# A change to a kernel

A Trainium2 kernel in raw Bass. Each change is traced through the code before it is run; then its result is given, and at the end why.

## The inputs

From the reference program:

~~~python
kernel_name = 'mk_metaformer_d2_conv_nchw256_r4_5c0ffc'
~~~

The reference program's inputs, by name, type and shape:

~~~text
x: float32 [4, 64, 56, 56]
L0_conv_conv1_w: float32 [16, 64]
L0_conv_bn_gamma: float32 [16]
L0_conv_bn_beta: float32 [16]
L0_conv_bn_mean: float32 [16]
L0_conv_bn_var: float32 [16]
L0_conv_conv2_w: float32 [196, 16]
L0_conv_conv2_b: float32 [196]
L0_ffn_gate_w: float32 [64, 16]
L0_ffn_gate_b: float32 [16]
L0_ffn_w1: float32 [16, 64, 128]
L0_ffn_w2: float32 [16, 64, 128]
L0_ffn_w3: float32 [16, 128, 64]
L1_conv_S1s: float32 [48, 64, 3, 3]
L1_conv_S2s: float32 [6, 72, 64]
L1_conv_U1s: float32 [6, 8, 64]
L1_conv_U2s: float32 [432, 64, 3, 3]
L1_conv_bias: float32 [64]
L1_ffn_U_i: float32 [64, 64]
L1_ffn_V_i: float32 [64, 64]
L1_ffn_b_i: float32 [64]
L1_ffn_U_f: float32 [64, 64]
L1_ffn_V_f: float32 [64, 64]
L1_ffn_b_f: float32 [64]
L1_ffn_U_c: float32 [64, 64]
L1_ffn_V_c: float32 [64, 64]
L1_ffn_b_c: float32 [64]
L1_ffn_U_o: float32 [64, 64]
L1_ffn_V_o: float32 [64, 64]
L1_ffn_b_o: float32 [64]
~~~

## The kernel

This version passes the check below. Parts that the changes do not touch are left out, as marked.

~~~python
import concourse.bass as bass
from concourse import mybir
from collections import namedtuple
from contextlib import ExitStack
F32 = mybir.dt.float32
F16 = mybir.dt.float16
I32 = mybir.dt.int32
U32 = mybir.dt.uint32
ACT = mybir.ActivationFunctionType
ALU = mybir.AluOpType
AX = mybir.AxisListType
B, C, H, W = 4, 64, 56, 56
Q = B // 2
TOK = Q * W
K7, PAD7 = 7, 3
G, GC, CR = 4, 16, 16
E, HID = 16, 128
TERMS, RANK = 6, 8
LR = TERMS * RANK
LK = 108
NK = TERMS * RANK * 9 // LK
HALF = W // 2
LN_C_EPS, LN_T_EPS, BN_EPS = 1e-6, 1e-5, 1e-5
GSCALE, WSCALE, XSCALE = 0.5, 64.0, 2.0 ** -3
O_MAX = 1.0 - 2.0 ** -24
HSCALE = 2.0 ** -14
GRID = 1.5 * 2.0 ** 13
CMHALF, CONE, CZERO, CHALF = range(4)
LEAD = 4
LAG = 6
XN_ROWS = PAD7 + H + LEAD
N3_TOP = 5
N3_ROWS = N3_TOP + H + 3
X_ROWS = H + LEAD + 1
FIRST = LEAD + 4
EG = 2
NG = E // EG
NT = K7
Places = namedtuple("Places", """MEAN MEAN_ORDER XC SQ VAR VE RSB RSC CONV1 RELU RED H1 SI H2 DB VV DBS HD W3 TAPA PA TAPD PROD CONV
LOGIT LG MAX IDX NM TANH PW GAT IXF DM DT DP DPLO DUPX X4 DUP XS OUT3 OUT2 PRE0 COPY RSE""")
def main_places():
    s = [12 + 5 * k for k in range(NG)]
    return Places(
        MEAN=(0, 1), MEAN_ORDER=(0, 1), XC=(1, 2), SQ=3, VAR=(4, 5), VE=6, RSB=(10, 11), RSC=12,
        CONV1=2, RELU=(4, 5), RED=7,
        H1=s, SI=[t + 1 for t in s], H2=[t + 1 for t in s], DB=[t + 2 for t in s], VV=[(t + 2, t + 3) for t in s],
        DBS=[t + 4 for t in s[:-1]] + [s[-1] + 3], HD=[],
        W3=[(t + 8, t + 9) for t in s[:-1]] + [(s[-1] + 5, s[-1] + 6)],
        TAPA=[t + 3 for t in s[:NT]], PA=[], TAPD=[(t + 4, t + 5) for t in s[:NT]], PROD=[(t + 4, t + 5) for t in s[:NT]],
        CONV=[2, 6, 7, 14, 19, 24, 29, 34, 39],
        LOGIT=16, LG=18, MAX=23, IDX=28, NM=24, TANH=27, PW=29,
        GAT=0, IXF=3, DM=((4, 5), (6, 8)), DT=(8, 9), DP=10, DPLO=11, DUPX=44, X4=47, DUP=54, XS=55, OUT3=54, OUT2=53,
        PRE0={51: (0, 1, 2), 52: (3, 4), 53: (5, 6), 54: (7, 8)}, COPY=None, RSE=None)
def head_places():
    s = [12 + 5 * k for k in range(NG)]
    return Places(
        MEAN=(2, 6), MEAN_ORDER=(1, 0), XC=(4, 7), SQ=8, VAR=(15, 15), VE=16, RSB=(27, 27), RSC=28,
        CONV1=0, RELU=(1, 1), RED=2,
        H1=[3] + [t + 2 for t in s[:-1]], SI=[4] + [t + 3 for t in s[:-1]], H2=[7] + [t + 3 for t in s[:-1]],
        DB=s, VV=[(t + 1, t + 1) for t in s], DBS=[], HD=[t + 3 for t in s],
        W3=[(t + 5, t + 5) for t in s],
        TAPA=[5] + [t + 4 for t in s[:NT - 1]], PA=[6] + s[1:NT], TAPD=[(t + 1, t + 1) for t in s[:NT]],
        PROD=[(t + 2, t + 2) for t in s[:NT]],
        CONV=[13, 15, 20, 25, 30, 35, 42, 45, 48],
        LOGIT=41, LG=46, MAX=47, IDX=49, NM=48, TANH=50, PW=51,
        GAT=0, IXF=0, DM=((0, 0), (0, 0)), DT=(1, 1), DP=2, DPLO=3, DUPX=50, X4=51, DUP=53, XS=54, OUT3=54, OUT2=54,
        PRE0={55: tuple(range(9))}, COPY=5, RSE=23)
OUT_FREE_AT = (13, 48)
PRODUCTS = 3 + 2 * 3
PRE1_AT = {3: (0, 1, 2, 3, 4), 6: (5, 6, 7, 8)}
SLOT = (2, 0, 1)
MAIN, HEAD = main_places(), head_places()
COMPOSE_AT = ({19: 4, 24: 4, 29: 4, 34: 4, 39: 4, 44: 4}, {14: 4, 19: 4, 24: 4, 29: 4, 34: 4, 39: 1})
SEL_AT, WMHI_AT, W3S_AT, RECHI_AT, RECNEG_AT = (29, 30), (29, 30), 31, 33, 52
CONST_AT, IDUP_AT, SELZ_AT = 30, 35, 40
WMLO_AT, WC_AT = (33, 38, 43, 48), (45, 51)
def build_program(nc, x, conv1_w, bn_gamma, bn_beta, bn_mean, bn_var, conv2_w, conv2_b, gate_w, gate_b,
                  w1, w2, w3, S1s, S2s, U1s, U2s, conv_bias, U_i, V_i, b_i, U_c, V_c, b_c, U_o, V_o, b_o, out):
    with ExitStack() as ctx:
        def sb(name, shape, dt=F32):
            return ctx.enter_context(nc.sbuf_tensor(name, shape, dt))
        def pb(name):
            return ctx.enter_context(nc.psum_tensor(name, [128, 512], F32))
        def sem(name):
            return ctx.enter_context(nc.semaphore(name))
        X = sb("X", [128, X_ROWS, Q, W])
        XN = sb("XN", [128, XN_ROWS, Q, W + 2 * PAD7])
        N3 = sb("N3", [128, N3_ROWS, Q, W + 2])
        SL = sb("SL", [128, 4, Q, W])
        XC = sb("XC", [128, 4, Q, W])
        SQ = sb("SQ", [128, 4, Q, W])
        VE = sb("VE", [TOK, 4, 2])
        RS_Y = sb("RS_Y", [TOK, 4, 2])
        RSE = sb("RSE", [TOK, 4, 2, C])
        RSB = sb("RSB", [128, 4, Q, W])
        CST = sb("CST", [128, 4])
        XN2 = sb("XN2", [128, TOK])
        XN4 = sb("XN4", [128, TOK])
        XD2 = sb("XD2", [128, 2, TOK], F16)
        XD4 = sb("XD4", [128, 2, TOK], F16)
        X4S = sb("X4S", [128, 2 * TOK], F16)
        RES2A = sb("RES2A", [128, Q, W])
        RES2 = sb("RES2", [128, Q, W])
        RES3A = sb("RES3A", [128, Q, W])
        RES3 = sb("RES3", [128, Q, W])
        RES4A = sb("RES4A", [128, Q, W])
        RES4 = sb("RES4", [128, Q, W])
        W1C = sb("W1C", [128, 3, 2, CR])
        REP = sb("REP", [33, 128])
        W2T = sb("W2T", [33, G * K7 * K7])
        BNV = sb("BNV", [CR, 4])
        BNT = sb("BNT", [CR, 4])
        BNS = sb("BNS", [CR, 2])
        BN = sb("BN", [96, 2])
        PM3 = sb("PM3", [96, 3, 2])
        PM = sb("PM", [128, 2])
        MHI = sb("MHI", [128, 1])
        MLO = sb("MLO", [128, 1])
# ... lines 119 to 122 left out
        WT = sb("WT", [128, K7 * K7, 2, G, GC], F16)
        RED = sb("RED", [128, TOK], F16)
        ACC = sb("ACC", [128, 4 * TOK])
        PD = sb("PD", [128, 4 * TOK])
        PA = sb("PA", [128, 3 * TOK])
        STG = sb("STG", [128, 2, E, HID])
        WM = sb("WM", [128, 2, 2, E, HID], F16)
        W3 = sb("W3", [128, E, C])
        GW = sb("GW", [128, 2, E])
        GB = sb("GB", [1, 2, E])
        GBB = sb("GBB", [TOK, 2, E])
        SEL = sb("SEL", [128, 2, E, HID], F16)
        DP = sb("DP", [128, TOK], F16)
        DH = sb("DH", [2 * E, TOK], F16)
        XS = sb("XS", [128, 2 * TOK], F16)
        LG = sb("LG", [TOK, 2, E])
        MX = sb("MX", [TOK, 2, 8])
        NMX = sb("NMX", [TOK, 2])
        IX = sb("IX", [TOK, 2, 8], U32)
        IXF = sb("IXF", [TOK, 2, 8])
        PT = sb("PT", [TOK, 2])
        PW = sb("PW", [TOK, 2, 2])
        DM = sb("DM", [TOK, 2, 2, E])
        IOTI = sb("IOTI", [TOK, E], I32)
        IOT = sb("IOT", [TOK, E])
        SI = sb("SI", [128, EG * 2 * TOK])
        VV = sb("VV", [128, EG * 2 * TOK])
        DBS = sb("DBS", [128, EG * 2 * TOK])
        HD = sb("HD", [128, 2, EG, 2, TOK])
# ... lines 152 to 155 left out
        WC = sb("WC", [128, 9, 128])
        CB = sb("CB", [128, 1])
        UF = sb("UF", [128, 3, C])
        UH = sb("UH", [128, 3, C], F16)
        UL = sb("UL", [128, 3, C], F16)
        UX = sb("UX", [128, 2, 3, 2, C], F16)
        BF = sb("BF", [33, 3, C])
        BH = sb("BH", [33, 3, C], F16)
        BX = sb("BX", [128, 3, 2, C], F16)
        ONEH = sb("ONEH", [128, TOK], F16)
        VF = sb("VF", [128, 3, C])
        VH = sb("VH", [128, 3, C], F16)
        VW = sb("VW", [128, 3, 2, C], F16)
        VB = sb("VB", [128, 3, 2, C], F16)
        ONE = sb("ONE", [1, TOK])
        HIST = sb("HIST", [128, W, B])
        G6 = sb("G6", [128, B, 6])
        O5 = sb("O5", [128, B, 5])
        HR = sb("HR", [128, B], F16)
        H5 = sb("H5", [128, B, 5], F16)
        OUT = sb("OUT", [128, Q, W])
        ID = sb("ID", [128, 128])
        IDUP = sb("IDUP", [128, 2, 2, 128], F16)
        MEAN = sb("MEAN", [128, 128])
        MEAN2 = sb("MEAN2", [128, 2])
        GATES = [pb(f"GATES{k}") for k in range(2)]
        CT = pb("CT")
        TAPB = pb("TAPB")
        H1B = pb("H1B")
        H2B = pb("H2B")
        DB = pb("DB")
        YB = pb("YB")
        ADD3 = CT[:, 0:12].rearrange("z (b k) -> z b k", k=3)
        CELL = CT[:, 16:28].rearrange("z (b k) -> z b k", k=3)
        TC5 = CT[:, 32:52].rearrange("z (b k) -> z b k", k=5)
        gates = [g[:, 0:HALF * B * 3].rearrange("z (k b t) -> z t b k", b=B, k=3) for g in GATES]
        REDF = TAPB[64:96, TOK:2 * TOK]
        YE, YC = YB[:, 0:TOK], YB[:, TOK:2 * TOK]
        LOGITS = YB[0:TOK, 2 * TOK:2 * TOK + 2 * E]
        DT = TAPB[0:2 * E, 0:TOK]
        X4D = GATES[0][:, 0:2 * TOK]
        def means(lstm):
            return ((H1B, H2B) if lstm else GATES)
        def variance(lstm):
            return H2B[0:TOK, 0:8] if lstm else CT[0:TOK, 128:136]
        def spread(lstm):
            return DB if lstm else GATES[1]
        def logits(lstm):
            return LOGITS if lstm else CT[0:TOK, 144:144 + 2 * E]
        def last_taps(lstm, k):
            return TAPB if lstm or k == 0 else GATES[0]
        def dispatch(lstm):
            return DT if lstm else YB[0:2 * E, 256:256 + TOK]
        def sems(names):
            return [sem(n) for n in names.split()]
# ... lines 211 to 214 left out
        (mean_done, xc_done, sq_done, var_done, ve_done, rs_step, rsb_done, rsc_done, xn_done, xn4_done, xd_step, cp_ready, cp_step) = \
            norm_sems = sems(
            "mean_done xc_done sq_done var_done ve_done rs_step rsb_done rsc_done xn_done xn4_done xd_step cp_ready cp_step")
        (conv1_done, relu_done, redlo_done, tapa_done, cpa_done, pa_done, tapd_done, prod_done, acc_step, slot1_done) = inv_sems = sems(
            "conv1_done relu_done redlo_done tapa_done cpa_done pa_done tapd_done prod_done acc_step slot1_done")
        (logit_done, gat_ready, gat_step, nm_done, tanh_done, pw_done, ixf_done, dm_done, dT_done, dp_step, dup_done,
         xs_done) = gate_sems = sems(
            "logit_done gat_ready gat_step nm_done tanh_done pw_done ixf_done dm_done dT_done dp_step dup_done "
            "xs_done")
        (h1_done, si_done, h2_done, v_done, db_done, dbs_done, hd_done, hd7_done, w3_done) = expert_sems = sems(
            "h1_done si_done h2_done v_done db_done dbs_done hd_done hd7_done w3_done")
# ... lines 226 to 232 left out
        E_SKIP, C_SKIP = 2, 4
# ... lines 234 to 237 left out
        N_X = 2 * Q
# ... lines 239 to 242 left out
        def col(v):
            return v.rearrange("(a b) -> a b", b=1)
        def row(v):
            return v.rearrange("(a b) -> a b", a=1)
        halves = [slice(64 * p, 64 * p + 64) for p in range(2)]
        REC_SCALES = ((slice(0, 1), GSCALE), (slice(1, 3), 0.5 * GSCALE))
        def x_loads(a, b):
            return [(X[64 * p:64 * p + 64, a:b, q, :], x_dram[p, :, q, a:b, :]) for p in range(2) for q in range(Q)]
# ... lines 251 to 292 left out
        def rows(engine, a, b):
            return nc.Fori(a, b, engines=bass.OrderedEngineSet([engine.engine]), hint_back_edge=True,
                           head_slot={engine.engine: 0})
        def const(k, like):
            shape = list(like.shape)
            c = CST[0:shape[0], k:k + 1]
            for _ in range(len(shape) - 2):
                c = c.unsqueeze(1)
            return c.broadcast_to(shape)
        def window(row_j, i, j0, n):
            a = XN[:, row_j + i, :, j0:j0 + W]
            return bass.AP(a.tensor, a.offset, [a.ap[0], [1, n], a.ap[1], a.ap[2]])
        RSN = 3
        CPN = 4
        XDN = 4
        ACN = 2 * NT + 1
        GAT = 3
        def rsqrt_spread(pool, done, base):
            pool.tensor_tensor(RS_Y[:, :, :], VE[:, :, :], const(CMHALF, VE[:, :, :]), ALU.pow).then_inc(done, 1)
            pool.wait_ge(done, base + 1)
            for k in range(2):
                pool.tensor_tensor(RSE[:, 2 * k:2 * k + 2], RS_Y[:, 2 * k:2 * k + 2].unsqueeze(3).broadcast_to([TOK, 2, 2, C]),
                                   const(CONE, RSE[:, 2 * k:2 * k + 2]), ALU.mult).then_inc(done, 1)
        def out_half(pool, j, half):
            r = j - LAG
            ws = slice(half * HALF, (half + 1) * HALF)
            pool.wait_ge(h_done, 1 + r * W + (half + 1) * HALF)
            pool.wait_ge(ostored, 16 + 32 * r)
            for p in range(2):
                h = HIST[64 * p:64 * p + 64, ws, :].rearrange("z w (q p) -> z p q w", p=2)[:, p]
                pool.tensor_tensor(OUT[64 * p:64 * p + 64, :, ws], h,
                                   CST[64 * p:64 * p + 64, CHALF:CHALF + 1].unsqueeze(1).broadcast_to([64, Q, HALF]),
                                   ALU.mult).then_inc(ocopy_done, 1)
            pool.wait_ge(ocopy_done, 1 + 4 * r + 2 * half + 2)
            pool.tensor_tensor(OUT[:, :, ws], OUT[:, :, ws], RES4[:, :, ws], ALU.add).then_inc(oadd_done, 1)
        def acc(k):
            return 2 * k - 1 if k else 0
        def accumulate(pool, j, k):
            a = 1 + ACN * j + acc(k)
            pool.wait_ge(pa_done, 1 + NT * j + k + 1)
            if k == 0:
                pool.wait_ge(prod_done, 1 + 2 * NT * j + 2)
            else:
                pool.wait_ge(acc_step, a)
            pool.tensor_tensor(ACC[:, 0:3 * TOK], ACC[:, 0:3 * TOK], PA[:, :], ALU.add).then_inc(acc_step, 1)
            if k:
                pool.wait_ge(prod_done, 1 + 2 * NT * j + 2 * k + 2)
                pool.wait_ge(acc_step, a + 1)
                pool.tensor_tensor(ACC[:, :], ACC[:, :], PD[:, :], ALU.add).then_inc(acc_step, 1)
        def slot1(pool, j):
            n = 1 + ACN * j + 2 * NT - 1
            pool.wait_ge(acc_step, n)
            pool.tensor_tensor(ACC[:, 0:2 * TOK], ACC[:, 0:2 * TOK], ACC[:, 2 * TOK:4 * TOK], ALU.add).then_inc(acc_step, 1)
            pool.wait_ge(acc_step, n + 1)
            pool.tensor_tensor(ACC[:, 0:TOK], ACC[:, 0:TOK], ACC[:, TOK:2 * TOK], ALU.add).then_inc(acc_step, 1)
            pool.wait_ge(acc_step, n + 2)
            pool.wait_ge(cp_step, 1 + CPN * j + 4)
            pool.tensor_tensor(SL[:, 1], ACC[:, 0:TOK].rearrange("z (q w) -> z q w", q=Q), X[:, j, :, :],
                               ALU.add).then_inc(slot1_done, 1)
        def pool_head_row(pool, j):
            pre = j >= C_SKIP
# ... lines 354 to 357 left out
            pool.wait_ge(rs_step, 1 + RSN * j)
            pool.tensor_tensor(RS_Y[:, :, :], VE[:, :, :], const(CMHALF, VE[:, :, :]), ALU.pow).then_inc(rs_step, 1)
            accumulate(pool, j, 2)
            pool.tensor_copy(SL[:, 0], X[:, j + (LEAD + 1), :, :])
# ... lines 362 to 364 left out
            pool.wait_ge(dupx_done, 1 + j)
            pool.tensor_tensor(XN[:, j + (LEAD + PAD7), :, PAD7:PAD7 + W], XC[:, 0], RSB[:, 0], ALU.mult)
            if j >= 2:
                pool.tensor_tensor(N3[:, j + (N3_TOP - 3), :, 1:1 + W], XC[:, 2], RSB[:, 2], ALU.mult)
            pool.tensor_tensor(XN2[:, :].rearrange("z (q w) -> z q w", q=Q), XC[:, 1], RSB[:, 1], ALU.mult).then_inc(xn_done, 1)
            if pre:
                pool.tensor_tensor(XN4[:, :].rearrange("z (q w) -> z q w", q=Q), XC[:, 3], RSB[:, 3], ALU.mult).then_inc(xn4_done, 1)
            else:
                pool.sem_inc(xn4_done, 1)
# ... lines 374 to 384 left out
            for k, (xd, xn) in enumerate(digits):
                pool.tensor_tensor(xd[:, 0].rearrange("z (q w) -> z q w", q=Q), XC[:, 2 * k + 1], RSB[:, 2 * k + 1],
                                   ALU.mult).then_inc(xd_step, 1)
            if not pre:
                pool.sem_inc(xd_step, 1)
            accumulate(pool, j, 5)
# ... lines 391 to 393 left out
            for xd, xn in digits:
                pool.tensor_tensor(xd[:, 1], xn[:, :], xd[:, 0], ALU.subtract).then_inc(xd_step, 1)
            if not pre:
                pool.sem_inc(xd_step, 1)
            accumulate(pool, j, 6)
            slot1(pool, j)
        def pool_row(pool, j, involution):
# ... lines 401 to 407 left out
            if involution:
                pool.tensor_tensor(XN[:, j + (LEAD + PAD7), :, PAD7:PAD7 + W], XC[:, 0], RSB[:, 0], ALU.mult)
            pool.tensor_tensor(XN2[:, :].rearrange("z (q w) -> z q w", q=Q), XC[:, 1], RSB[:, 1], ALU.mult)
            pool.tensor_tensor(N3[:, j + (N3_TOP - 3), :, 1:1 + W], XC[:, 2], RSB[:, 2], ALU.mult).then_inc(xn_done, 1)
            pool.tensor_tensor(XN4[:, :].rearrange("z (q w) -> z q w", q=Q), XC[:, 3], RSB[:, 3], ALU.mult).then_inc(xn4_done, 1)
            x = 1 + XDN * j
            for k, (xd, xn) in enumerate(((XD2, XN2), (XD4, XN4))):
                s = 2 * k + 1
                pool.tensor_tensor(xd[:, 0].rearrange("z (q w) -> z q w", q=Q), XC[:, s], RSB[:, s], ALU.mult).then_inc(xd_step, 1)
            pool.wait_ge(slot2_done, 1 + j)
            pool.wait_ge(slot3_done, 1 + j)
# ... lines 419 to 438 left out
            for k in range(NG):
                if involution and k < NT:
                    pool.wait_ge(cpa_done, 1 + NT * j + k + 1)
                    pool.tensor_tensor(PA[:, :].rearrange("z (k q w) -> z k q w", k=3, q=Q),
                                       PA[:, :].rearrange("z (k q w) -> z k q w", k=3, q=Q), window(j, k, 4, 3),
                                       ALU.mult).then_inc(pa_done, 1)
                pool.wait_ge(v_done, 1 + 2 * NG * j + 2 * k + (2 if k < NG - 1 else 1))
                pool.wait_ge(dbs_done, 1 + NG * j + k + 1)
                pool.wait_ge(w3_done, NG * j + k)
                if k < NG - 1:
                    pool.tensor_tensor(HD[:, k % 2].rearrange("z e p n -> z (e p n)"), VV[:, :], DBS[:, :],
                                       ALU.mult).then_inc(hd_done, 1)
                else:
                    for m, done in enumerate((hd7_done, hd_done)):
                        s = slice(2 * TOK * m, 2 * TOK * (m + 1))
                        if m:
                            pool.wait_ge(v_done, 1 + 2 * NG * j + 2 * k + 2)
                        pool.tensor_tensor(HD[:, k % 2, m].rearrange("z p n -> z (p n)"), VV[:, s], DBS[:, s],
                                           ALU.mult).then_inc(done, 1)
                if involution and k < NT:
# ... lines 459 to 466 left out
            else:
                pool.wait_ge(cp_step, 1 + CPN * j + 4)
                pool.tensor_tensor(SL[:, 1], CST[:, CZERO:CZERO + 1].unsqueeze(1).broadcast_to([128, Q, W]),
                                   CST[:, CZERO:CZERO + 1].unsqueeze(1).broadcast_to([128, Q, W]), ALU.mult).then_inc(slot1_done, 1)
            pool.wait_ge(slot1_done, 1 + j + 1)
            out_half(pool, j, 1)
        @block.gpsimd
        def _(pool):
# ... lines 475 to 514 left out
            for i in range(LEAD):
                pool.tensor_tensor(XN[:, i + PAD7, :, PAD7:PAD7 + W], XC[:, i], RSB[:, i], ALU.mult).then_inc(lead_xn, 1)
            for j in range(LAG):
                if j == 2:
# ... lines 519 to 524 left out
        def act_fill(act, j, t, involution, lstm, experts, pre):
            P = MAIN if lstm else HEAD
            if t == P.SQ:
                act.wait_ge(xc_done, 1 + 2 * j + 2)
                act.activation(SQ[:, :, :, :], XC[:, :, :, :], ACT.Square).then_inc(sq_done, 1)
            if t == P.VE:
                act.wait_ge(var_done, 1 + j + 1)
                act.wait_ge(rs_step, 1 + RSN * j)
                vb = variance(lstm).rearrange("z (s p) -> z s p", s=4)
                for k, eps in ((0, LN_C_EPS), (1, LN_T_EPS)):
                    act.activation(VE[:, k:4:2], vb[:, k:4:2], ACT.Copy, bias=eps).then_inc(ve_done, 1)
            if t == P.COPY:
                act.wait_ge(slot1_done, 1 + j)
                act.wait_ge(slot2_done, 1 + j)
                act.wait_ge(slot3_done, 1 + j)
# ... lines 540 to 546 left out
            if t == P.RSE:
                act.wait_ge(rs_step, 1 + RSN * j + 1)
                for k in range(2):
                    act.activation(RSE[:, 2 * k:2 * k + 2], RS_Y[:, 2 * k:2 * k + 2].unsqueeze(3).broadcast_to([TOK, 2, 2, C]),
                                   ACT.Copy).then_inc(rs_step, 1)
            if t == P.RSC:
                act.wait_ge(rsb_done, 1 + j + 1)
                act.wait_ge(xn4_done, 1 + j)
                act.activation(RSB[:, :, :, :].rearrange("z s q w -> z (s q w)"), spread(lstm)[:, 0:4 * TOK], ACT.Copy)\
                    .then_inc(rsc_done, 1)
            if involution:
# ... lines 558 to 562 left out
                if t == P.RELU[1]:
                    act.activation(REDF, TAPB[64:96, 0:TOK], ACT.Relu, scale=BN[64:96, 0:1], bias=BN[64:96, 1:2])\
                        .then_inc(relu_done, 1)
                if lstm and t in P.TAPA:
                    k = P.TAPA.index(t)
                    act.wait_ge(tapa_done, 1 + NT * j + k + 1)
                    act.wait_ge(acc_step, 1 + ACN * j + (acc(k - 1) + 1 if k else 0))
                    act.activation(PA[:, :], TAPB[:, 0:3 * TOK], ACT.Copy).then_inc(cpa_done, 1)
            if t == P.NM:
                act.wait_ge(gat_step, 1 + GAT * j + 2)
# ... lines 573 to 586 left out
            if t == P.XS:
                act.wait_ge(dup_done, 1 + j + 1)
                act.activation(XS[:, :], H1B[:, 0:2 * TOK], ACT.Copy).then_inc(xs_done, 1)
            if pre and t == P.X4:
                act.wait_ge(dupx_done, 1 + j + 1)
                act.activation(X4S[:, :], X4D[:, :], ACT.Copy, scale=XSCALE).then_inc(x4_done, 1)
            if experts and t in P.SI:
# ... lines 594 to 596 left out
                act.activation(SI[:, :], H1B[:, 0:EG * 2 * TOK], ACT.Silu, scale=1 / WSCALE).then_inc(si_done, 1)
            if experts and lstm and t in P.DBS:
                k = P.DBS.index(t)
                act.wait_ge(db_done, 1 + NG * j + k + 1)
                act.wait_ge(hd_done, 1 + NG * j + k)
                act.activation(DBS[:, :], DB[:, 0:EG * 2 * TOK], ACT.Copy).then_inc(dbs_done, 1)
        def act_registers(act, j, t, involution):
            P = MAIN
            n = (j - LAG) * W + t
            act.to_reg(1 + n + 1)
            if t < W - 1:
                act.to_reg(1 + n + 2)
            if t == P.SQ:
                act.to_reg(1 + 2 * j + 2)
            if t == P.VE:
                act.to_reg(1 + j + 1)
                act.to_reg(1 + RSN * j)
            if t in (P.RSC, P.DP, P.NM, P.TANH, P.PW, P.XS, P.X4):
                act.to_reg(1 + j + 1)
            if involution:
                if t == P.RELU[0]:
                    act.to_reg(1 + j + 1)
                if t in P.TAPA:
                    k = P.TAPA.index(t)
                    act.to_reg(1 + NT * j + k + 1)
                    act.to_reg(1 + ACN * j + (acc(k - 1) + 1 if k else 0))
            if t == P.NM:
                act.to_reg(1 + GAT * j + 2)
            if t in P.SI:
                k = P.SI.index(t)
                act.to_reg(1 + NG * j + k + 1)
                act.to_reg(1 + 2 * NG * j + 2 * k)
            if t in P.DBS:
                k = P.DBS.index(t)
                act.to_reg(1 + NG * j + k + 1)
                act.to_reg(1 + NG * j + k)
# ... lines 633 to 680 left out
        def _(act):
            for dst, src in x_loads(0, FIRST):
                act.dma_start(dst, src).then_inc(ld_x, 16)
            act.wait_ge(set_pool, 4)
            act.activation(PT[:, 0:1], CST[0:TOK, CZERO:CZERO + 1], ACT.Copy)
            act.wait_ge(lead_xc, 1)
            act.activation(SQ[:, :, :, :], XC[:, :, :, :], ACT.Square).then_inc(lead_sq, 1)
            act.wait_ge(lead_var, 1)
            act.activation(VE[:, :, :], H2B[0:TOK, 0:8].rearrange("z (s p) -> z s p", s=4), ACT.Copy, bias=LN_C_EPS)\
                .then_inc(lead_ve, 1)
            act.wait_ge(w2m_set, 1)
            for g in range(1, G):
                last = act.activation(WT[:, :, 1, g, :], W2M[:, 1, g, :].unsqueeze(2).broadcast_to([128, K7 * K7, GC]), ACT.Copy)
            last.then_inc(wt_set, 1)
            act.wait_ge(lead_rsb, 1)
            act.activation(RSB[:, :, :, :].rearrange("z s q w -> z (s q w)"), DB[:, 0:4 * TOK], ACT.Copy).then_inc(lead_rsc, 2)
            act.wait_ge(set_dve, 3)
            for j in range(LAG):
                act_head_row(act, j)
            with rows(act, LAG, H) as j:
                act_row(act, j, True, True, True, True)
            with rows(act, H, H + LAG) as j:
                act_row(act, j, False, True, True, True)
        def dve_fill(dve, j, t, involution, lstm, experts, pre):
            P = MAIN if lstm else HEAD
            for n, k in enumerate(P.MEAN_ORDER):
                if t == P.XC[n]:
                    s = slice(2 * k, 2 * k + 2)
                    dve.wait_ge(mean_done, 1 + 2 * j + n + 1)
                    dve.tensor_tensor(XC[:, s].rearrange("z s q w -> z (s q w)"), SL[:, s].rearrange("z s q w -> z (s q w)"),
                                      means(lstm)[k][:, 0:2 * TOK], ALU.subtract).then_inc(xc_done, 1)
            if involution and t == P.RED:
                dve.wait_ge(relu_done, 1 + 2 * j + 2)
                dve.scalar_tensor_tensor(out=RED[64:96, :], in0=REDF, scalar=1.0, in1=RED[64:96, :], op0=ALU.mult, op1=ALU.subtract)\
                    .then_inc(redlo_done, 1)
            if t in P.PA:
                k = P.PA.index(t)
                dve.wait_ge(tapa_done, 1 + NT * j + k + 1)
                dve.wait_ge(acc_step, 1 + ACN * j + (acc(k - 1) + 1 if k else 0))
                dve.tensor_tensor(PA[:, :].rearrange("z (k q w) -> z k q w", k=3, q=Q),
                                  last_taps(lstm, k)[:, 0:3 * TOK].rearrange("z (k q w) -> z k q w", k=3, q=Q), window(j, k, 4, 3),
                                  ALU.mult).then_inc(pa_done, 1)
            if experts:
                for h in range(2):
                    if t in [v[h] for v in P.VV]:
                        k = [v[h] for v in P.VV].index(t)
                        s = slice(2 * TOK * h, 2 * TOK * (h + 1))
                        if h == 0:
                            dve.wait_ge(db_done, 1 + NG * j + k + 1)
                        dve.tensor_tensor(VV[:, s], SI[:, s], H2B[:, s], ALU.mult).then_inc(v_done, 1)
            if involution:
                for h in range(2):
                    if t in [v[h] for v in P.PROD]:
                        k = [v[h] for v in P.PROD].index(t)
                        s = slice(2 * TOK * h, 2 * TOK * (h + 1))
                        if not lstm and h == 0:
                            dve.wait_ge(acc_step, 1 + ACN * j + (acc(k - 1) + 2 if k > 1 else 0))
                        dve.wait_ge(tapd_done, 1 + 2 * NT * j + 2 * k + (h + 1 if lstm else 2))
                        dve.tensor_tensor((PD if k else ACC)[:, s].rearrange("z (k q w) -> z k q w", k=2, q=Q),
                                          TAPB[:, s].rearrange("z (k q w) -> z k q w", k=2, q=Q), window(j, k, 2 * h, 2),
                                          ALU.mult).then_inc(prod_done, 1)
            if experts and t in P.HD:
                k = P.HD.index(t)
                dve.wait_ge(v_done, 1 + 2 * NG * j + 2 * k + 2)
                dve.wait_ge(w3_done, NG * j + k)
                if k < NG - 1:
                    dve.tensor_tensor(HD[:, k % 2].rearrange("z e p n -> z (e p n)"), VV[:, :], DB[:, 0:EG * 2 * TOK],
                                      ALU.mult).then_inc(hd_done, 1)
                else:
                    for m, done in enumerate((hd7_done, hd_done)):
                        s = slice(2 * TOK * m, 2 * TOK * (m + 1))
                        dve.tensor_tensor(HD[:, k % 2, m].rearrange("z p n -> z (p n)"), VV[:, s], DB[:, s],
                                          ALU.mult).then_inc(done, 1)
            gating(dve, j, t, P, lstm)
            if t == P.DPLO:
                dve.wait_ge(dp_step, 1 + 3 * j + 2)
                dve.tensor_tensor(DP[32:64, :], dispatch(lstm), DH[:, :], ALU.subtract).then_inc(dp_step, 1)
            if lstm and t == OUT_FREE_AT[0]:
                dve.wait_ge(ocopy_done, 1 + 4 * (j - LAG))
                dve.sem_inc(gat_ready, 1)
            if lstm and t == OUT_FREE_AT[1]:
                dve.wait_ge(ocopy_done, 1 + 4 * (j - LAG) + 2)
                dve.sem_inc(gat_ready, 1)
            if pre and t == P.OUT3:
                dve.wait_ge(w3_done, 1 + NG * (j + 1))
                dve.scalar_tensor_tensor(out=SL[:, 3], in0=YC.rearrange("z (q w) -> z q w", q=Q), scalar=CB[:, 0:1],
                                         in1=RES3[:, :, :], op0=ALU.add, op1=ALU.add).then_inc(slot3_done, 1)
            if t == P.OUT2:
                if experts:
                    dve.wait_ge(w3_done, 1 + NG * (j + 1))
                    dve.tensor_tensor(SL[:, 2], RES2[:, :, :], YE.rearrange("z (q w) -> z q w", q=Q), ALU.add)\
                        .then_inc(slot2_done, 1)
                else:
                    dve.wait_ge(cp_step, 1 + CPN * j + 4)
                    dve.tensor_copy(SL[:, 2], RES2[:, :, :]).then_inc(slot2_done, 1)
        def gating(dve, j, t, P, lstm):
            a = 1 + GAT * j
            if t == P.GAT:
                dve.wait_ge(pw_done, 1 + 2 * j)
                dve.wait_ge(dT_done, 1 + j)
                dve.wait_ge(gat_step, a)
                dve.sem_inc(gat_ready, 1)
            if t == P.IXF:
                dve.tensor_copy(IXF[:, :, 0:2], IX[:, :, 0:2]).then_inc(ixf_done, 1)
            for p in range(2):
                for m in range(2):
                    if t == P.DM[p][m]:
                        if p == 0 and m == 0:
                            dve.wait_ge(ixf_done, 1 + j + 1)
                        last = dve.tensor_scalar(DM[:, m, p, :], IOT[:, :], IXF[:, p, m:m + 1], PW[:, p, m:m + 1],
                                                 ALU.is_equal, ALU.mult)
                        if p == 1:
                            last.then_inc(dm_done, 1)
            if t == P.LG:
# ... lines 795 to 810 left out
        def fill_registers(dve, j, t, involution, lstm, experts):
            P = MAIN if lstm else HEAD
            if not lstm:
                return
            if t < W - 1:
# ... lines 816 to 818 left out
            if t == P.GAT:
                dve.to_reg(1 + 2 * j)
                dve.to_reg(1 + j)
                dve.to_reg(1 + GAT * j)
            for n, k in enumerate(P.MEAN_ORDER):
                if t == P.XC[n]:
                    dve.to_reg(1 + 2 * j + n + 1)
            if t == P.DM[0][0] or t == P.LG:
# ... lines 827 to 842 left out
            for k in range(NG):
                if experts and t == P.VV[k][0]:
                    dve.to_reg(1 + NG * j + k + 1)
                if involution and k < NT and t in P.PROD[k]:
                    h = P.PROD[k].index(t)
                    dve.to_reg(1 + 2 * NT * j + 2 * k + h + 1)
                    dve.lower_ap(window(j, k, 2 * h, 2))
        def h_times_c(dve, t):
            dve.scalar_tensor_tensor(out=ADD3[:, :, 2], in0=HIST[:, t, :], scalar=0.5, in1=CELL[:, :, 2],
                                     op0=ALU.mult, op1=ALU.mult).then_inc(step_in, 1)
# ... lines 853 to 885 left out
        def link(dve, ins):
            steps[0] += 1
            ins.then_inc(setup_step, 1)
            dve.wait_ge(setup_step, steps[0])
        def dve_head_row(dve, j):
            for t in range(W):
# ... lines 892 to 912 left out
                if j == 1 and t in WC_AT:
                    h = halves[WC_AT.index(t)]
                    dve.wait_ge(wc_set, 1)
                    dve.tensor_scalar(WC[h, 0:8, h], DB[0:64, 0:8 * C].rearrange("z (k c) -> z k c", k=8),
                                      1.0 / (2 * TERMS), None, ALU.mult)
                    dve.tensor_scalar(WC[h, 8, h], H2B[0:64, 0:C], 1.0 / (2 * TERMS), None, ALU.mult).then_inc(h_set, 1)
        @block.vector
        def _(dve):
            link(dve, dve.memset(MEAN[:, :], 0.0))
            link(dve, dve.memset(MEAN[0:64, 0:64], 1.0 / C))
            link(dve, dve.memset(MEAN[64:128, 64:128], 1.0 / C))
            link(dve, dve.memset(MEAN2[:, :], 0.0))
            for p in range(2):
# ... lines 926 to 930 left out
            dve.wait_ge(lead_mean, 1)
            dve.tensor_tensor(XC[:, :, :, :], X[:, 0:LEAD], H1B[:, 0:4 * TOK].rearrange("z (s q w) -> z s q w", s=4, q=Q),
                              ALU.subtract).then_inc(lead_xc, 1)
            for tile_, v in ((REP, 0.0), (PM, 1.0), (MHI, 0.0), (MLO, 0.0), (RED, 1.0), (ONE, 1.0), (DP, 0.0), (XS, 0.0)):
# ... lines 935 to 981 left out
        def prefill(pe, c, k):
            if k < 3:
                return pe.matmul(GATES[c][:, SLOT[k] * TOK:(SLOT[k] + 1) * TOK], BX[:, k].rearrange("z m c -> z (m c)"),
                                 ONEH[:, :], start=(k == 0), stop=False, skip_group_check=True)
            d, g = divmod(k - 3, 3)
            xs = X4S[:, :].rearrange("z (p q w) -> z p q w", p=2, q=Q)[:, :, :, c * HALF:(c + 1) * HALF]
            return pe.matmul(GATES[c][:, SLOT[g] * TOK:(SLOT[g] + 1) * TOK].rearrange("z (q p t) -> z p q t", q=Q, p=2),
                             UX[:, d, g].rearrange("z m c -> z (m c)"), xs, start=False, stop=False, skip_group_check=True)
        def variances(pe, bank, a, b):
            for k in range(a, b):
                last = pe.matmul(bank[:, 2 * k:2 * k + 2], SQ[:, k].rearrange("z q w -> z (q w)"), MEAN2[:, :],
                                 start=True, stop=True, skip_group_check=True)
            return last
        def spread_rs(pe, bank, a, b):
            for k in range(a, b):
                last = pe.matmul(bank[:, k * TOK:(k + 1) * TOK], RSE[:, k].rearrange("z p c -> z (p c)"),
                                 ID[0:TOK, 0:TOK], start=True, stop=True, skip_group_check=True)
            return last
        def taps(pe, bank, i, j0, a, b):
            for m in range(a, b):
                last = pe.matmul(bank[:, m * TOK:(m + 1) * TOK], WT[:, i * K7 + j0 + m].rearrange("z p g c -> z (p g c)"),
                                 RED[:, :], start=(m == 0), stop=True, skip_group_check=True)
            return last
        def expert_in(pe, bank, which, k):
            for m in range(EG):
                for part in range(2):
                    last = pe.matmul(bank[:, m * 2 * TOK:(m + 1) * 2 * TOK], WM[:, which, part, EG * k + m, :], XS[:, :],
                                     start=(m == 0 and part == 0), stop=(part == 1), skip_group_check=True)
            return last
        def expert_out(pe, k, m, first):
            for p in range(2):
                last = pe.matmul(YE[64 * p:64 * p + 64, :], W3[:, EG * k + m, :], HD[:, k % 2, m, p, :],
                                 start=first, stop=(k == NG - 1 and m == EG - 1), skip_group_check=True)
            return last
        def duplicate(pe, bank, xd):
            for p in range(2):
                for d in range(2):
                    last = pe.matmul(bank[:, p * TOK:(p + 1) * TOK], IDUP[:, d, p, :], xd[:, d, :],
                                     start=(p == 0 and d == 0), stop=(d == 1), skip_group_check=True)
            return last
        def pe_fill(pe, j, t, involution, lstm, experts, pre):
            P = MAIN if lstm else HEAD
            for n, k in enumerate(P.MEAN_ORDER):
                if t == P.MEAN[n]:
                    if n == 0:
                        pe.wait_ge(xs_done, 1 + j)
                        if not lstm:
                            pe.wait_ge(xn4_done, 1 + j)
                            pe.wait_ge(sq_done, 1 + j)
                    if k == 0 and not lstm:
                        pe.wait_ge(slot1_done, 1 + j)
                        pe.wait_ge(x4_done, 1 + j)
                    if k == 1:
                        pe.wait_ge(slot2_done, 1 + j)
                        pe.wait_ge(slot3_done, 1 + j)
                    pe.matmul(means(lstm)[k][:, 0:2 * TOK], MEAN[:, :], SL[:, 2 * k:2 * k + 2].rearrange("z s q w -> z (s q w)"),
                              start=True, stop=True, skip_group_check=True).then_inc(mean_done, 1)
            if involution:
                if t == P.CONV1:
                    pe.wait_ge(prod_done, 1 + 2 * NT * j)
                    if not lstm:
                        pe.wait_ge(pa_done, 1 + NT * j)
                    pe.matmul(TAPB[0:96, 0:TOK], W1C[:, :, :, :].rearrange("z r p o -> z (r p o)"),
                              XN[:, j + PAD7, :, PAD7:PAD7 + W], start=True, stop=True).then_inc(conv1_done, 1)
                if t in P.TAPA:
                    k = P.TAPA.index(t)
                    if k == 0:
                        pe.wait_ge(redlo_done, 1 + j + 1)
                        if lstm:
                            pe.wait_ge(dp_step, 1 + 3 * j + 3)
                    elif lstm:
                        pe.wait_ge(prod_done, 1 + 2 * NT * j + 2 * k)
                    else:
                        pe.wait_ge(pa_done, 1 + NT * j + k)
                        if k == 1:
                            pe.wait_ge(xc_done, 1 + 2 * j + 2)
                    taps(pe, last_taps(lstm, k), k, 4, 0, 3).then_inc(tapa_done, 1)
                if t in [v[0] for v in P.TAPD]:
                    k = [v[0] for v in P.TAPD].index(t)
                    if lstm:
                        pe.wait_ge(cpa_done, 1 + NT * j + k + 1)
                        if k > 1:
                            pe.wait_ge(acc_step, 1 + ACN * j + acc(k - 1) + 2)
                    elif k == 0:
                        pe.wait_ge(pa_done, 1 + NT * j + 1)
                    else:
                        pe.wait_ge(prod_done, 1 + 2 * NT * j + 2 * k)
                    taps(pe, TAPB, k, 0, 0, 3).then_inc(tapd_done, 1)
                    if not lstm:
                        taps(pe, TAPB, k, 0, 3, 4).then_inc(tapd_done, 1)
            for k in range(2):
                if t == P.VAR[k]:
                    if k == 0:
                        pe.wait_ge(sq_done, 1 + j + 1)
                    last = variances(pe, variance(lstm), 2 * k, 2 * k + 2)
                    if k == 1:
                        last.then_inc(var_done, 1)
            for k in range(2):
                if t == P.RSB[k]:
                    if k == 0:
                        pe.wait_ge(rs_step, 1 + RSN * j + 3)
                        if lstm:
                            pe.wait_ge(dbs_done, 1 + NG * j)
                    last = spread_rs(pe, spread(lstm), 2 * k, 2 * k + 2)
                    if k == 1:
                        last.then_inc(rsb_done, 1)
            if t == P.LOGIT:
                pe.wait_ge(xn_done, 1 + j + 1)
                if not pre:
                    pe.wait_ge(slot2_done, 1 + j)
                pe.matmul(logits(lstm), XN2[:, :], GW[:, :, :].rearrange("z p e -> z (p e)"), start=not lstm or not pre, stop=True,
                          skip_group_check=True).then_inc(logit_done, 1)
            if lstm:
                for k in PRE1_AT.get(t, ()):
                    if k == 0:
                        pe.wait_ge(step_in, 1 + 2 * (j - LAG) * W)
                    last = prefill(pe, 1, k)
                    if k == PRODUCTS - 1:
                        last.then_inc(pre1_done, 1)
            if experts and t in P.H1:
                k = P.H1.index(t)
                pe.wait_ge(si_done, 1 + NG * j + k)
                if k == 0 and lstm:
                    pe.wait_ge(xc_done, 1 + 2 * j + 2)
                expert_in(pe, H1B, 0, k).then_inc(h1_done, 1)
            if involution and lstm and t in [v[1] for v in P.TAPD]:
                k = [v[1] for v in P.TAPD].index(t)
                pe.wait_ge(prod_done, 1 + 2 * NT * j + 2 * k + 1)
                taps(pe, TAPB, k, 0, 3, 4).then_inc(tapd_done, 1)
            if experts and t in P.H2:
                k = P.H2.index(t)
                if k == 0 and lstm:
                    pe.wait_ge(ve_done, 1 + 2 * j + 2)
                pe.wait_ge(v_done, 1 + 2 * NG * j + 2 * k)
                expert_in(pe, H2B, 1, k).then_inc(h2_done, 1)
            if experts and t in P.DB:
                k = P.DB.index(t)
                pe.wait_ge(hd_done, 1 + NG * j + k)
                pe.wait_ge(si_done, 1 + NG * j + k + 1)
                if k == 0:
                    if lstm:
                        pe.wait_ge(rsc_done, 1 + j + 1)
                    pe.wait_ge(dp_step, 1 + 3 * j + 3)
                for m in range(EG):
                    for p in range(2):
                        last = pe.matmul(DB[:, (2 * m + p) * TOK:(2 * m + p + 1) * TOK], SEL[:, p, EG * k + m, :], DP[:, :],
                                         start=(m == 0 and p == 0), stop=True, skip_group_check=True)
                last.then_inc(db_done, 1)
            if pre:
                for k in P.PRE0.get(t, ()):
                    if k == 0:
                        pe.wait_ge(x4_done, 1 + j + 1)
                    last = prefill(pe, 0, k)
                    if k == PRODUCTS - 1:
                        last.then_inc(pre0_done, 1)
            if experts:
                for m in range(EG):
                    if t in [v[m] for v in P.W3]:
                        k = [v[m] for v in P.W3].index(t)
                        if m == 0 and k < NG - 1:
                            pe.wait_ge(hd_done, 1 + NG * j + k + 1)
                        if k == NG - 1:
                            pe.wait_ge((hd7_done, hd_done)[m], (1 + j + 1, 1 + NG * (j + 1))[m])
                        if m == 0 and k == 0 and lstm:
                            pe.wait_ge(gat_step, 1 + GAT * j + 1)
                        if m == 1 and k == NG - 1:
                            pe.wait_ge(cp_step, 1 + CPN * j + 4)
                            pe.wait_ge(res4a_done, 1 + j + 1)
                        last = expert_out(pe, k, m, k == 0 and m == 0 and not pre)
                        if m == EG - 1:
                            last.then_inc(w3_done, 1)
            for k in range(9):
                if pre and t == P.CONV[k]:
                    di, dj = divmod(k, 3)
                    if lstm and k and P.CONV[k - 1] <= P.LG < P.CONV[k]:
                        pe.wait_ge(gat_step, 1 + GAT * j + 1)
                    last = pe.matmul(YC, WC[:, k, :], N3[:, j + (N3_TOP - 5 + di), :, dj:dj + W],
                                     start=(k == 0), stop=(k == 8), skip_group_check=True)
                    if k == 8:
                        last.then_inc(conv_done, 1)
# ... lines 1162 to 1175 left out
            if pre:
                if t == P.DUPX:
                    pe.wait_ge(xd_step, 1 + 4 * j + 4)
                    if not lstm:
                        pe.wait_ge(pa_done, 1 + NT * (j + 1))
                    if lstm:
                        pe.wait_ge(step_in, 1 + 2 * ((j - LAG) * W + HALF))
                    duplicate(pe, GATES[0], XD4).then_inc(dupx_done, 1)
        def multiply_loaded(pe, out, weights, moving):
            return pe.add_instruction(mybir.InstMatmult(
                name=nc.get_next_instruction_name(), engine=mybir.EngineType.PE, start_tensor_calc=False, stop_tensor_calc=True,
                ldweights=False, tile_size=(128, 128), tile_position=(0, 0), bass_skip_group_check=True,
                ins=[pe.lower_ap(moving), pe.lower_ap(weights)], outs=[pe.lower_ap(out)]))
        def pe_registers(pe, j, t, involution):
            P = MAIN
            if t == P.MEAN[0]:
                pe.wait_ge(slot1_done, 1 + j)
                pe.wait_ge(xn4_done, 1 + j)
                pe.wait_ge(sq_done, 1 + j)
            if involution and t == P.CONV1:
                pe.to_reg(1 + 2 * NT * j)
                pe.lower_ap(XN[:, j + PAD7, :, PAD7:PAD7 + W])
            if t == P.VAR[0]:
                pe.to_reg(1 + j + 1)
            if t == P.DT[0]:
                pe.to_reg(1 + 2 * j + 1)
                pe.to_reg(1 + j + 1)
            if t == P.DT[1]:
                pe.to_reg(1 + 2 * j + 2)
            if t == P.RSB[0]:
                pe.to_reg(1 + RSN * j + 3)
                pe.to_reg(1 + NG * j)
# ... lines 1208 to 1213 left out
            for k in range(NG):
                if t == P.H1[k]:
                    pe.to_reg(1 + NG * j + k)
                if t == P.H2[k]:
                    pe.to_reg(1 + 2 * NG * j + 2 * k)
                if t == P.DB[k]:
                    pe.to_reg(1 + NG * j + k)
                    pe.to_reg(1 + NG * j + k + 1)
                if t == P.W3[k][0]:
                    pe.to_reg(1 + NG * j + k + 1)
                if involution and k < NT:
                    if t == P.TAPA[k]:
                        pe.to_reg(1 + 2 * NT * j + 2 * k if k else 1 + j + 1)
                    if t == P.TAPD[k][0]:
                        pe.to_reg(1 + NT * j + k + 1)
                        if k > 1:
                            pe.to_reg(1 + ACN * j + acc(k - 1) + 2)
                    if t == P.TAPD[k][1]:
                        pe.to_reg(1 + 2 * NT * j + 2 * k + 1)
            for k in range(9):
# ... lines 1234 to 1253 left out
        def compose(pe, a, b):
            for n in range(a, b):
                k, m = divmod(n, NK + 1)
                bank, c = (DB, C * k) if k < 8 else (H2B, 0)
                if m == 0:
                    last = pe.matmul(bank[0:64, c:c + C], S1[:, :, k], U1[:, :], start=True, stop=False, skip_group_check=True)
                else:
                    last = pe.matmul(bank[0:64, c:c + C], U2[:, m - 1, :, k], S2[:, m - 1, :], start=False, stop=(m == NK),
                                     skip_group_check=True)
            return last
# ... lines 1264 to 1285 left out
        def _(pe):
            pe.wait_ge(mean_set, 1)
            pe.wait_ge(ld_x, 16 * N_X)
            pe.matmul(H1B[:, 0:4 * TOK], MEAN[:, :], X[:, 0:LEAD].rearrange("z s q w -> z (s q w)"), start=True, stop=True)\
                .then_inc(lead_mean, 1)
            pe.wait_ge(lead_sq, 1)
# ... lines 1292 to 1313 left out
_INS = ["x", "L0_conv_conv1_w", "L0_conv_bn_gamma", "L0_conv_bn_beta", "L0_conv_bn_mean", "L0_conv_bn_var",
# ... lines 1315 to 1318 left out
def kernel(**inputs):
# ... lines 1320 to 1325 left out
    for name in _INS:
        a = _np.ascontiguousarray(inputs[name])
        arrays[f"in_{name}_dram"] = a
        args.append(nc.dram_tensor(f"in_{name}_dram", a.shape, _mybir.dt.from_np(a.dtype), kind="ExternalInput").ap())
    args.append(nc.dram_tensor("out_0_dram", (B, C, H, W), F32, kind="ExternalOutput").ap())
# ... lines 1331 to 1334 left out
~~~

## The check

Each version is built for the chip and then run in the instruction-level simulator with its race detector on. The run must end, and the outputs must be finite and agree with the reference within bounds. A version can fail by a data race, a semaphore race, a deadlock, NaN or inf, wrong values, a read of memory that it has not written, or a refusal by the build. The simulator fills memory that was never written with NaN and refuses most reads of bytes that still belong to an earlier tile. The race detector takes semaphore waits and drains, with what follows from them, as order. Queue order serves between TensorE's matmuls and transposes, except in the row-tile case below; on another engine it does not order a compute instruction's write after an earlier compute instruction's read, whatever the distance. It also counts as data races, when nothing orders them, two engines on one PSUM bank and 32-partition quadrant, reads included; two matmuls from different row tiles of one tiling mode into one bank and quadrant; and two Pool instructions in which different Q7 cores both read or both write the same 16 partitions, the cores being counted from each operand's start partition. A wait on an engine's compute instruction covers its earlier compute instructions. Most reads of SBUF or PSUM bytes last written under another tensor's name are refused, padding included.

## Change 1, to the kernel above

~~~diff
--- before.py
+++ after.py
@@ -54,13 +54,13 @@
 def head_places():
     s = [12 + 5 * k for k in range(NG)]
     return Places(
-        MEAN=(2, 6), MEAN_ORDER=(1, 0), XC=(4, 7), SQ=8, VAR=(15, 15), VE=16, RSB=(27, 27), RSC=28,
+        MEAN=(9, 11), MEAN_ORDER=(1, 0), XC=(10, 12), SQ=13, VAR=(15, 15), VE=16, RSB=(27, 27), RSC=28,
         CONV1=0, RELU=(1, 1), RED=2,
         H1=[3] + [t + 2 for t in s[:-1]], SI=[4] + [t + 3 for t in s[:-1]], H2=[7] + [t + 3 for t in s[:-1]],
-        DB=s, VV=[(t + 1, t + 1) for t in s], DBS=[], HD=[t + 3 for t in s],
+        DB=[8] + s[1:], VV=[(9, 9)] + [(t + 1, t + 1) for t in s[1:]], DBS=[], HD=[11] + [t + 3 for t in s[1:]],
         W3=[(t + 5, t + 5) for t in s],
-        TAPA=[5] + [t + 4 for t in s[:NT - 1]], PA=[6] + s[1:NT], TAPD=[(t + 1, t + 1) for t in s[:NT]],
-        PROD=[(t + 2, t + 2) for t in s[:NT]],
+        TAPA=[5] + [t + 4 for t in s[:NT - 1]], PA=[6] + s[1:NT], TAPD=[(8, 8)] + [(t + 1, t + 1) for t in s[1:NT]],
+        PROD=[(9, 9)] + [(t + 2, t + 2) for t in s[1:NT]],
         CONV=[13, 15, 20, 25, 30, 35, 42, 45, 48],
         LOGIT=41, LG=46, MAX=47, IDX=49, NM=48, TANH=50, PW=51,
         GAT=0, IXF=0, DM=((0, 0), (0, 0)), DT=(1, 1), DP=2, DPLO=3, DUPX=50, X4=51, DUP=53, XS=54, OUT3=54, OUT2=54,
@@ -736,6 +736,8 @@
                         if not lstm and h == 0:
                             dve.wait_ge(acc_step, 1 + ACN * j + (acc(k - 1) + 2 if k > 1 else 0))
                         dve.wait_ge(tapd_done, 1 + 2 * NT * j + 2 * k + (h + 1 if lstm else 2))
+                        if k == 0 and h == 0 and not lstm:
+                            dve.wait_ge(slot1_done, 1 + j)
                         dve.tensor_tensor((PD if k else ACC)[:, s].rearrange("z (k q w) -> z k q w", k=2, q=Q),
                                           TAPB[:, s].rearrange("z (k q w) -> z k q w", k=2, q=Q), window(j, k, 2 * h, 2),
                                           ALU.mult).then_inc(prod_done, 1)
~~~

### Trace

1. The hunks.
 - Hunk 1, `head_places`: MEAN (2,6)→(9,11), XC (4,7)→(10,12), SQ 8→13 (banks GATES, buffers SL, XC, SQ).
 - Same hunk: DB[0] 12→8, VV[0] 13→9, HD[0] 15→11 (banks DB, H2B), TAPD[0] 13→8, PROD[0] 14→9 (bank TAPB, buffer ACC). HEAD only, so rows j = 0..5.
 - Hunk 2, `dve_fill`: head PROD k=0, h=0 gains `dve.wait_ge(slot1_done, 1 + j)`.

2. Does PROD[0] overwrite ACC too early? `PA` k=0 waits acc_step 1+15j, the previous row's second fold. The Pool then still reads ACC in the add that increments slot1_done. Formerly XC k=0 at t=7 waited on MEAN k=0, which waits slot1_done 1+j. At t=9 that XC is still ahead (t=12), and the added wait replaces it: j=0 needs 1, j=5 needs 6. The previous row's `slot1` supplies it without needing row j, so there is no cycle. Closed by the added line.

3. TAPB order. TAPA[0] at 5 waits redlo_done j+2; PA[0] at 6 reads TAPB; TAPD[0] at 8 waits pa_done 7j+2; PROD[0] waits tapd_done 14j+3. TAPA[1] goes to GATES[0], and TAPD[1] at 18 waits prod_done 14j+3. The same bank is never touched by two engines unordered here.

4. Experts k=0, j≥2. DB[0] at 8 waits si_done 8j+2 (SI at 4), hd_done 8j+1 and dp_step 3j+4 (DPLO at 3). VV at 9 waits db_done; H2[0] was issued at 7, before DB on the PE queue. HD at 11 waits v_done 16j+3 and w3_done 8j. DB[1] at 17 then waits hd_done 8j+2. For j=2, the DVE's WC reads of DB and H2B at t=51 of row 1 precede redlo of row 2, on which PE has waited at t=5. That hazard closes.

5. MEAN to SQ. MEAN k=1 at 9, XC at 10, MEAN k=0 at 11, XC at 12, SQ at 13, VAR at 15. TAPA[1] at 16 waits xc_done 2j+3 before reusing GATES[0]. The Pool's next SL[:, 0] copy follows the chain through VE, so its reads are ordered. No cycle appears among these waits.

6. Which waits moved with MEAN? With n == 0: `pe.wait_ge(xs_done, 1 + j)`, then xn4_done and sq_done; with k == 1: slot2_done and slot3_done. They stood at t=2 and now stand at t=9. PE work now ahead of them: H1[0] at 3, TAPA[0] at 5, H2[0] at 7, TAPD[0] and DB[0] at 8.

7. H1[0] at t=3: `expert_in(pe, H1B, 0, k)` reads XS and writes H1B. The producer is `act.activation(XS[:, :], H1B[:, 0:2 * TOK], ACT.Copy).then_inc(xs_done, 1)` at t=54 of row j-1. What still orders these? H1[0]'s own wait is si_done 1+8j; for j=2 that is 17, met by SI[7] at t=45, nine places before XS on ACT. It does not cover XS.

8. Other PE waits before t=3. CONV1 at 0 waits prod_done and pa_done, both DVE work from t≤44. PRE0 at 55 waits x4_done, an ACT instruction at t=51, before XS. The DT matmul at 1 has its lines left out; its DM producer depends on pw_done, from ACT at t=51, again before XS. The first printed PE wait that reaches past XS is redlo_done at TAPA[0], t=5: redlo follows relu, which ACT issues at t=1 after XS. H2[0] is therefore covered, but H1[0] at 3 is not.

9. Does queue order help? XS is written on ACT and read on PE; the Trainium skill's architecture page says engines run in parallel and synchronize only through semaphores. So in row 3 PE may load XS while ACT writes it, and write bank H1B while ACT reads it. The PSUM page also counts TensorE writing a bank and quadrant ScalarE is reading as a collision. Rows 2 to 5 are exposed.

10. What could still close it: a redlo or relu wait in the omitted DT lines at t=1 would cover XS through ACT order, and `pe_registers` shows a second DT register of value 1+j+1 for the main rows. The head-row lines are not printed, and the head DT goes to YB, not TAPB.

11. Forecast: ACC, TAPB, DB and XC are held by printed waits. The fault met first is the unordered pair of ACT's XS copy (XS write, H1B read) and PE's H1[0] (XS read, H1B write), since the xs_done wait now follows H1[0]. A data race is expected, with the omitted DT wait as the remaining doubt.

Verdict before the run: it fails with a data race (chance of passing: 30 in 100).

### Result

The version failed with a data race.

~~~text
RaceCondition: Single-core race (core 0)
READ(XS) without proper synchronization with prior op WRITE(XS) which is Activation instruction #58, but this READ is only synchronized with Activation instructions through #57.
Prior Instruction I-1328 : ACT Activation wait:S[dup_done]>=3 out=[dt.float16@XS_set:[[224, 128], [1, 224]]] in=[dt.float32@H1B_set:[[512, 128], [1, 224]], 0, 1, 0] func=ActivationFunctionType.Copy  update:S[xs_done]++1
Current Instruction I-6720 :  PE Matmult wait:S[si_done]>=17 out=[dt.float32@H1B_set:[[512, 128], [1, 224]]] in=[dt.float16@XS_set:[[224, 128], [1, 224]], dt.float16@WM_set:[[8192, 128], [1, 128]]] start_tensor_calc=True stop_tensor_calc=False tile_size=(128, 128) tile_position=(0, 0) 
~~~

## Trying a fix

Steps 7 to 9 of the trace found this. `si_done>=17` is `1 + NG * j + k` with j = 2, k = 0: H1[0] at t=3. `dup_done>=3` marks row 1's XS copy. Its xs_done wait moved with MEAN to t=9, so the repair must put it before H1[0].

~~~diff
--- before.py
+++ after.py
@@ -1106,4 +1106,6 @@
                 if k == 0 and lstm:
                     pe.wait_ge(xc_done, 1 + 2 * j + 2)
+                if k == 0 and not lstm:
+                    pe.wait_ge(xs_done, 1 + j)
                 expert_in(pe, H1B, 0, k).then_inc(h1_done, 1)
             if involution and lstm and t in [v[1] for v in P.TAPD]:
~~~

The wait for 1+j, which is 3 in row 2, orders both the read of XS and the write of H1B after ACT's copy. The same count was already awaited at t=2 before the change, so no cycle is added. The remaining risk is an operand such as WM or SEL whose producer was covered by the slot2_done or xn4_done waits that also moved; the DT wait at t=1 likely covers the DVE ones, but its head lines are not printed. Chance of passing: 76 in 100.

The patched version passed the check.

The pass confirms that one wait before the head's H1[0] is enough for the check, and that the check finds no second fault behind the race; no chip ran the patched version. It cures the fault and keeps every moved slot of the change. It gives up only an overlap of H1[0] with the XS copy, which was the race itself. The forecast's "likely covers the DVE ones" guessed at left-out DT lines. The wait added for ACC in hunk 2 was not tested alone.

## Why change 1 failed

The deciding rule is the check's own: accesses on two engines are ordered by semaphore waits and what follows from them, and a wait placed later on PE's queue does not protect work ahead of it. In the passing kernel the slot order protected these lines, since MEAN k=1 at t=2 preceded H1[0] at t=3. A chip would be exposed to a stale or half-written XS, and a PSUM bank collision on H1B is possible too.

The trace in hindsight. Steps 6 to 8 decided it.

One statement in step 7 is likely false: for j=2 the 17 is "met by SI[7] at t=45". Step 4 itself starts experts at j≥2, and `E_SKIP` is 2, so row 1 would run no SI and the 17 would come from lines left out. From row 3 (25) the claim holds. The conclusion stands, since the message shows that the order reaches only #57.

Step 10's doubt, a cover in the left-out DT lines, is settled: none covers #58. The message reports only the XS half of step 9's pair; H1B appears in it only as an operand. The patched version passes with the waits that steps 2 to 5 rely on.

To carry over. When a table of issue slots moves an instruction later on its queue, list the waits issued with it and check every instruction now ahead of them for data or PSUM banks that only those waits ordered, here XS and H1B for H1[0].
